# Layer-1 projection bias as a 32-row matmul fed by DMA-placed rows, and block-diagonal operand loads shared between the SP and ACT queues

A Trainium2 kernel in raw Bass, reviewed for correctness before it was run.

## The reference

~~~python
import numpy as np
import jax
import jax.numpy as jnp
def _softmax(x, axis=-1):
    return jax.nn.softmax(x, axis=axis)
def _gelu(x):
    return jax.nn.gelu(x, approximate=True)
def _silu(x):
    return jax.nn.silu(x)
def _sigmoid(x):
    return jax.nn.sigmoid(x)
def _layernorm(x, axis=-1, eps=1e-05):
    m = jnp.mean(x, axis=axis, keepdims=True)
    v = jnp.var(x, axis=axis, keepdims=True)
    return (x - m) / jnp.sqrt(v + eps)
def _scatter_add(tgt, idx, src, axis=0):
    return tgt.at[idx].add(src)
def _segment_sum(src, seg, n):
    return jax.ops.segment_sum(src, seg, n)
kernel_name = 'mk_conv_preact_d2_conv_nhwc128_r4_c935c3'
def setup_inputs(seed: int=0):
    np.random.seed(seed)
    _w = jnp.asarray
    def _rec_inputs():
        import jax
        import jax.numpy as jnp
        _gk = jax.random.key(seed)
        x = -0.000125 + 0.9999 * jax.random.normal(jax.random.fold_in(_gk, 1), (16, 32, 32, 32), jnp.float32)
        return x
    x = _rec_inputs()
    def _L0_conv_setup():
        import jax, jax.numpy as jnp
        import numpy as np
        N, L, D = (16, 32, 32)
        H, C = (8, 16)
        EPS = 1e-05
        key = jax.random.key(seed)
        ks = jax.random.split(key, 10)
        s = 0.02
        return {'z': jax.random.normal(ks[0], (N, L, L, D), dtype=jnp.float32), 'ln_w': jnp.ones((D,), jnp.float32), 'ln_b': jnp.zeros((D,), jnp.float32), 'Wq': jax.random.normal(ks[1], (D, H * C), jnp.float32) * s, 'Wk': jax.random.normal(ks[2], (D, H * C), jnp.float32) * s, 'Wv': jax.random.normal(ks[3], (D, H * C), jnp.float32) * s, 'Wg': jax.random.normal(ks[4], (D, H * C), jnp.float32) * s, 'bg': jnp.zeros((H * C,), jnp.float32), 'Wo': jax.random.normal(ks[5], (H * C, D), jnp.float32) * s, 'bo': jnp.zeros((D,), jnp.float32)}
    _L0_conv_all = _L0_conv_setup()
    _L0_conv_in = {k: v for k, v in _L0_conv_all.items() if k in ('ln_w', 'ln_b', 'Wq', 'Wk', 'Wv', 'Wg', 'bg', 'Wo', 'bo')}
    del _L0_conv_all
    def _L1_conv_setup():
        import jax, jax.numpy as jnp
        import numpy as np
        EPS = 1e-05
        AXIS = 1
        def _sparse_norm(x, alpha, beta):
            m = jnp.mean(x)
            v = jnp.var(x)
            nv = jax.lax.stop_gradient((x - m) * jax.lax.rsqrt(v + EPS))
            return alpha * nv + beta
        def _lin(x, W, b):
            return jnp.einsum('bijc,oc->bijo', x, W) + b
        key = jax.random.key(seed)
        ks = jax.random.split(key, 8)
        L, Cin, Cd = (128, 32, 32)
        g = 1.0 / np.sqrt(2.0)
        std_proj = g * np.sqrt(2.0 / (Cin + Cd))
        std_gate = np.sqrt(2.0 / (Cin + Cd))
        def w(k, o, i, s):
            return (jax.random.normal(k, (o, i), jnp.float32) * s).astype(jnp.float32)
        return {'z': jax.random.normal(ks[0], (1, L, L, Cin), jnp.float32), 'alpha_in': jnp.ones((1,), jnp.float32), 'beta_in': jnp.zeros((1,), jnp.float32), 'W_la': w(ks[1], Cd, Cin, std_proj), 'b_la': jnp.zeros((Cd,), jnp.float32), 'W_ga': w(ks[2], Cd, Cin, std_gate), 'b_ga': jnp.zeros((Cd,), jnp.float32), 'W_lb': w(ks[3], Cd, Cin, std_proj), 'b_lb': jnp.zeros((Cd,), jnp.float32), 'W_gb': w(ks[4], Cd, Cin, std_gate), 'b_gb': jnp.zeros((Cd,), jnp.float32), 'alpha_o': jnp.ones((1,), jnp.float32), 'beta_o': jnp.zeros((1,), jnp.float32), 'W_go': w(ks[5], Cin, Cin, std_gate), 'b_go': jnp.zeros((Cin,), jnp.float32), 'W_lo': w(ks[6], Cin, Cd, std_proj), 'b_lo': jnp.zeros((Cin,), jnp.float32)}
    _L1_conv_all = _L1_conv_setup()
    _L1_conv_in = {k: v for k, v in _L1_conv_all.items() if k in ('alpha_in', 'beta_in', 'W_la', 'b_la', 'W_ga', 'b_ga', 'W_lb', 'b_lb', 'W_gb', 'b_gb', 'alpha_o', 'beta_o', 'W_go', 'b_go', 'W_lo', 'b_lo')}
    del _L1_conv_all
    return {'x': x, 'L0_conv_ln_w': _L0_conv_in['ln_w'], 'L0_conv_ln_b': _L0_conv_in['ln_b'], 'L0_conv_Wq': _L0_conv_in['Wq'], 'L0_conv_Wk': _L0_conv_in['Wk'], 'L0_conv_Wv': _L0_conv_in['Wv'], 'L0_conv_Wg': _L0_conv_in['Wg'], 'L0_conv_bg': _L0_conv_in['bg'], 'L0_conv_Wo': _L0_conv_in['Wo'], 'L0_conv_bo': _L0_conv_in['bo'], 'L1_conv_alpha_in': _L1_conv_in['alpha_in'], 'L1_conv_beta_in': _L1_conv_in['beta_in'], 'L1_conv_W_la': _L1_conv_in['W_la'], 'L1_conv_b_la': _L1_conv_in['b_la'], 'L1_conv_W_ga': _L1_conv_in['W_ga'], 'L1_conv_b_ga': _L1_conv_in['b_ga'], 'L1_conv_W_lb': _L1_conv_in['W_lb'], 'L1_conv_b_lb': _L1_conv_in['b_lb'], 'L1_conv_W_gb': _L1_conv_in['W_gb'], 'L1_conv_b_gb': _L1_conv_in['b_gb'], 'L1_conv_alpha_o': _L1_conv_in['alpha_o'], 'L1_conv_beta_o': _L1_conv_in['beta_o'], 'L1_conv_W_go': _L1_conv_in['W_go'], 'L1_conv_b_go': _L1_conv_in['b_go'], 'L1_conv_W_lo': _L1_conv_in['W_lo'], 'L1_conv_b_lo': _L1_conv_in['b_lo']}
def reference(x, L0_conv_ln_w, L0_conv_ln_b, L0_conv_Wq, L0_conv_Wk, L0_conv_Wv, L0_conv_Wg, L0_conv_bg, L0_conv_Wo, L0_conv_bo, L1_conv_alpha_in, L1_conv_beta_in, L1_conv_W_la, L1_conv_b_la, L1_conv_W_ga, L1_conv_b_ga, L1_conv_W_lb, L1_conv_b_lb, L1_conv_W_gb, L1_conv_b_gb, L1_conv_alpha_o, L1_conv_beta_o, L1_conv_W_go, L1_conv_b_go, L1_conv_W_lo, L1_conv_b_lo):
    import jax
    import jax.numpy as jnp
    def _L0_conv_ref(z, ln_w, ln_b, Wq, Wk, Wv, Wg, bg, Wo, bo):
        import jax, jax.numpy as jnp
        import numpy as np
        N, L, D = (16, 32, 32)
        H, C = (8, 16)
        EPS = 1e-05
        n, l, _, d = z.shape
        mu = jnp.mean(z, axis=-1, keepdims=True)
        var = jnp.var(z, axis=-1, keepdims=True)
        zn = (z - mu) * jax.lax.rsqrt(var + EPS) * ln_w + ln_b
        q = (zn @ Wq).reshape(n, l, l, H, C)
        k = (zn @ Wk).reshape(n, l, l, H, C)
        v = (zn @ Wv).reshape(n, l, l, H, C)
        g = jax.nn.sigmoid(zn @ Wg + bg).reshape(n, l, l, H, C)
        att = jnp.einsum('iabhc,jabhc->ijabh', q, k) * (1.0 / np.sqrt(C))
        att = jax.nn.softmax(att, axis=1)
        o = jnp.einsum('ijabh,jabhc->iabhc', att, v) * g
        out = o.reshape(n, l, l, H * C) @ Wo + bo
        return out
    def _L1_conv_ref(z, alpha_in, beta_in, W_la, b_la, W_ga, b_ga, W_lb, b_lb, W_gb, b_gb, alpha_o, beta_o, W_go, b_go, W_lo, b_lo):
        import jax, jax.numpy as jnp
        import numpy as np
        EPS = 1e-05
        AXIS = 1
        def _sparse_norm(x, alpha, beta):
            m = jnp.mean(x)
            v = jnp.var(x)
            nv = jax.lax.stop_gradient((x - m) * jax.lax.rsqrt(v + EPS))
            return alpha * nv + beta
        def _lin(x, W, b):
            return jnp.einsum('bijc,oc->bijo', x, W) + b
        zn = _sparse_norm(z, alpha_in, beta_in)
        a = jax.nn.sigmoid(_lin(zn, W_ga, b_ga)) * _lin(zn, W_la, b_la)
        b = jax.nn.sigmoid(_lin(zn, W_gb, b_gb)) * _lin(zn, W_lb, b_lb)
        if AXIS == 1:
            k = jnp.einsum('bitc,bjtc->bijc', a, b)
        else:
            k = jnp.einsum('btic,btjc->bijc', a, b)
        kn = _sparse_norm(k, alpha_o, beta_o)
        return jax.nn.sigmoid(_lin(zn, W_go, b_go)) * _lin(kn, W_lo, b_lo)
    def _gn(v, G=32, eps=1e-05):
        B_, H_, W_, C_ = v.shape
        g = v.reshape(B_, H_, W_, G, C_ // G)
        m = jnp.mean(g, axis=(1, 2, 4), keepdims=True)
        s = jnp.var(g, axis=(1, 2, 4), keepdims=True)
        return ((g - m) / jnp.sqrt(s + eps)).reshape(v.shape)
    def _ln_c(v, eps=1e-06):
        m = jnp.mean(v, axis=-1, keepdims=True)
        s = jnp.var(v, axis=-1, keepdims=True)
        return (v - m) / jnp.sqrt(s + eps)
    def _ln_t(v, eps=1e-05):
        m = jnp.mean(v, axis=-1, keepdims=True)
        s = jnp.var(v, axis=-1, keepdims=True)
        return (v - m) / jnp.sqrt(s + eps)
    def _to_tokens(v):
        B_, H_, W_, C_ = v.shape
        return v.reshape(B_, H_ * W_, C_)
    def _from_tokens(t, like):
        return t.reshape(like.shape)
    x = x + _L0_conv_ref(_gn(x), L0_conv_ln_w, L0_conv_ln_b, L0_conv_Wq, L0_conv_Wk, L0_conv_Wv, L0_conv_Wg, L0_conv_bg, L0_conv_Wo, L0_conv_bo)
    x = x + _L1_conv_ref(_gn(x), L1_conv_alpha_in, L1_conv_beta_in, L1_conv_W_la, L1_conv_b_la, L1_conv_W_ga, L1_conv_b_ga, L1_conv_W_lb, L1_conv_b_lb, L1_conv_W_gb, L1_conv_b_gb, L1_conv_alpha_o, L1_conv_beta_o, L1_conv_W_go, L1_conv_b_go, L1_conv_W_lo, L1_conv_b_lo)
    return x
_drawn_inputs = setup_inputs
def setup_inputs(seed=0):
    import zlib
    import numpy as np
    out = dict(_drawn_inputs(seed))
    spreads = {'L0_conv_ln_w': (1.0, 0.6),
     'L0_conv_ln_b': (0.0, 0.8),
     'L0_conv_bg': (0.0, 0.8),
     'L0_conv_bo': (0.0, 0.1),
     'L1_conv_b_la': (0.0, 0.324),
     'L1_conv_b_ga': (0.0, 0.649),
     'L1_conv_b_lb': (0.0, 0.293),
     'L1_conv_b_gb': (0.0, 0.487),
     'L1_conv_b_go': (0.0, 0.471),
     'L1_conv_b_lo': (0.0, 0.3)}
    factors = {'L0_conv_Wq': 8.0,
     'L0_conv_Wk': 8.0,
     'L0_conv_Wv': 8.0,
     'L0_conv_Wg': 8.0,
     'L0_conv_Wo': 8.0}
    for name, (base, spread) in spreads.items():
        noise = np.random.default_rng([zlib.crc32(name.encode()), seed]).standard_normal(out[name].shape)
        drawn = base * np.exp(spread * noise) if base else spread * noise
        out[name] = jnp.asarray(drawn.astype(out[name].dtype))
    for name, factor in factors.items():
        out[name] = (out[name] * factor).astype(out[name].dtype)
    return out
~~~

## The kernel before

This version passed the check below.

Parts that the change does not touch are left out, as marked.

~~~python
import concourse.bass as bass
from concourse import mybir
from contextlib import ExitStack
f32 = mybir.dt.float32
f16 = mybir.dt.float16
bf16 = mybir.dt.bfloat16
ACT = mybir.ActivationFunctionType
ALU = mybir.AluOpType
AX = mybir.AxisListType
N, L, D, H, C = 16, 32, 32, 8, 16
A2, A4 = 4, 8
SB = 4
NS = L // SB
QS = SB * A4
COLS = QS * N
HP = H // 2
EPS = 1e-5
HI, LO = 0, 1
def build(nc, x, ln_w, ln_b, Wq, Wk, Wv, Wg, bg, Wo, bo, al_in, be_in, W_la, b_la, W_ga, b_ga,
          W_lb, b_lb, W_gb, b_gb, al_o, be_o, W_go, b_go, W_lo, b_lo, out):
    ctx = ExitStack()
    with ctx:
        def sb(name, shape, dt=f32):
            return ctx.enter_context(nc.sbuf_tensor(name, shape, dt))
        sem_names = {}
        def sem(name):
            s = ctx.enter_context(nc.semaphore(name))
# ... lines 28 to 37 left out
        Z = sb("Z", [128, 2, A4, 2, A2, D, SB], f16)
        t_sb = sb("t_sb", [128, 2, QS, H, N], f16)
        S_sb = sb("S_sb", [128, QS, A2, N])
        PP = sb("PP", [128, 2, QS, 128], f16)
        P2 = PP[:, 0].rearrange("p q (k m) -> p q k m", k=2)
        PT = PP[:, 1]
# ... lines 44 to 76 left out
        gn_sh = sb("gn_sh", [128, D])
        scrap = sb("scrap", [128, 1])
        minus_half = sb("minus_half", [128, D])
        ln_inv = sb("ln_inv", [128, A2 * SB])
        ln_mu = sb("ln_mu", [128, 2, A2 * SB])
        ln_var = sb("ln_var", [128, 2, A2 * SB])
        ln_ve = sb("ln_ve", [128, 2, A2 * SB])
        ln_rs = sb("ln_rs", [128, 2, A2 * SB])
        st1 = sb("st1", [128, 2, NS, N])
        w1_in = sb("w1_in", [128, A2, D])
        w2_in = sb("w2_in", [64, A2, D])
        w12_f = sb("w12_f", [128, 192])
        W1_p = sb("W1_p", [128, 2, 2, 2, D, 2], f16)
        Wgo_bd = sb("Wgo_bd", [128, 2, A2, D], f16)
        Wlo_bd = sb("Wlo_bd", [128, A2, D])
        b1_in = sb("b1_in", [128, 2, 2, D])
        b1_r = sb("b1_r", [128, 2, 2, 2, D])
        b1_s = sb("b1_s", [128, 3, 2, 2, D], bf16)
        B1 = sb("B1", [128, 2, 2, D, A2], bf16)
        ones_bf = sb("ones_bf", [128, 128], bf16)
        ones_col = sb("ones_col", [128, 1])
        col = sb("col", [128, 17])
        g2 = sb("g2", [128, 12, N])
        ksum = sb("ksum", [128, 2, 8])
        ksum2 = sb("ksum2", [128, 2])
        (Bgo, Blo, Ain, Bin, Aout, Bout, V, RV, KR, KS, KT, CV, T0, BGH, RW, BOH, BLH) = range(17)
        gn_sq = th[:, :, :, :].rearrange("p k h c -> p (k h c)").rearrange("p (e m) -> p e m", e=A2)
        gn_x = [S_sb[:, 16 * k:16 * k + 16].rearrange("p q a n -> p (q a n)") for k in (0, 1)]
        z1 = [t_sb[:, k].rearrange("p q h i -> p (q h i)").rearrange("p (a n b) -> p a n b", a=A4, n=N)
              for k in (HI, LO)]
        z1f = [v.rearrange("p (f n b) -> p f n b", f=A4, n=4)
               for v in (zc[:, :, :, :, :].rearrange("p k a b d -> p (k a b d)"), sq[:, :])]
        a_buf = [u_sb[:, 2 * k:2 * k + 2].rearrange("p h q i -> p (h q i)")
                 .rearrange("p (c i) -> p c i", c=D) for k in (0, 1)]
        b_buf = [u_sb[:, 4 + 2 * k:6 + 2 * k].rearrange("p h q i -> p (h q i)")
                 .rearrange("p (c i) -> p c i", c=D) for k in (0, 1)]
        x_perm = u_sb[:, :, :, :].rearrange("p h q i -> p (h q i)").rearrange("p (b e d) -> p b e d", b=L, e=A2)
        bbd = [PP[:, :, :, :].rearrange("p k q m -> p (k q m)").bitcast(f32)
               .rearrange("p (n c j) -> p n c j", n=4, j=L), x_tok[:, :, :, :].rearrange("p a b c -> p (a b c)").rearrange("p (n c j) -> p n c j", n=4, j=L)]
        gt = [S_sb[:, 4 * k:4 * k + 4].rearrange("p q a n -> p (q a n)")
              .rearrange("p (m c a) -> p m (c a)", a=A2, m=2) for k in range(6)]
        bank_p = lambda i: PS[(0, 1, 2, 5, 6, 7)[i % 6]]
        x1_nfb = xT[:, :].rearrange("p (b n f) -> p b n f", f=A4, n=N)
        k_sb = og[:, :, :].rearrange("p h c -> p (h c)")
# ... lines 121 to 133 left out
        zn_dram = nc.dram_tensor("zn_dram", [N, A4, NS, 2, A2, D * SB], f16, kind="Internal").ap()
        k_dram = nc.dram_tensor("k_dram", [D, A4, A2, N * L], f32, kind="Internal").ap()
        PS = [ctx.enter_context(nc.psum_tensor(f"PS{i}", [128, 512], f32)) for i in range(8)]
# ... lines 137 to 141 left out
        bank_w = PS[7]
        x_in = [sem(f"x_in{i}") for i in range(A2)]
        wts_in = sem("wts_in")
        wts2_in = sem("wts2_in")
        zeros_w = sem("zeros_w")
        zeros_z = sem("zeros_z")
        sq_ok = sem("sq_ok")
        sqred = sem("sqred")
        gn_ok = sem("gn_ok")
        x_sum = sem("x_sum")
        rsq = sem("rsq")
        rsq_k = sem("rsq_k")
        gn_mm = sem("gn_mm")
        wT_mm = sem("wT_mm")
        wprep = sem("wprep")
        wprep_a = sem("wprep_a")
        zeros_w2 = sem("zeros_w2")
        wprep2 = sem("wprep2")
        xp_ok = sem("xp_ok")
        xT_mm = sem("xT_mm")
        xT_ok = sem("xT_ok")
        ln_v0 = sem("ln_v0")
        ln_0 = sem("ln_0")
        ln_f = sem("ln_f")
        ln_z = sem("ln_z")
        ln_v = sem("ln_v")
        ln_q = sem("ln_q")
        ln_a = sem("ln_a")
        zn_st = [sem("zn_st0"), sem("zn_st1")]
        Z_ld = [sem("Z_ld0"), sem("Z_ld1")]
        zbd_ld = sem("zbd_ld")
        zT_mm = sem("zT_mm")
        zT_ok = sem("zT_ok")
        t_mm = sem("t_mm")
        t_hi = sem("t_hi")
        t_lo = sem("t_lo")
        g_mm = sem("g_mm")
# ... lines 179 to 199 left out
        g2_mm = sem("g2_mm")
        bbd_z = sem("bbd_z")
        z1_m = [sem("z1_m0"), sem("z1_m1")]
        z1_h = sem("z1_h")
# ... lines 204 to 206 left out
        pj_th = sem("pj_th")
        pj_ok = sem("pj_ok")
        bbd_ld = [sem("bbd_ld0"), sem("bbd_ld1")]
        k_mm = sem("k_mm")
        k_cp = sem("k_cp")
        k_sq = sem("k_sq")
# ... lines 213 to 227 left out
        out_st = sem("out_st")
        WPREP2 = 16 + 12 + 1 + 5 + 3
        LZ0, LF, LZ, LV = 7, 2, 5, 4
        LOOPS = (NS - 4) // 2
        LO_ORDER = (0, 1, 2, 3, 6, 7, 4, 5)
        FIN_ORDER = (0, 2, 1, 4, 3, 5, 7, 6)
        PE_X1 = (0, 1, 3, 6)
        ADD_ORDER = tuple(i for i in FIN_ORDER if i not in PE_X1)
        FIN_BANK = (5, 3, 0, 4, 1, 7, 6, 2)
        ACT_OUT = (0, 1, 2, 3, 5)
        NZ_MASKS, NZ_Z = 15, 3
        WTS, WTS2 = 16 * 9, 16 * 16
        def bcast(ap, axis, n):
            v = ap.unsqueeze(axis)
            return v.to_broadcast([n if i == axis else s for i, s in enumerate(v.shape)])
        edb = lambda z: z.rearrange("p e b d -> p e d b")
        def wait_zn(engine, j):
            if j == 0:
                engine.wait_ge(ln_0, LZ0)
            else:
                engine.wait_ge(ln_z, LZ * j)
        block = ctx.enter_context(nc.Block())
        x_src = x.rearrange("n (f e) b c -> (n f) e (b c)", e=A2)
        out_dst = out.rearrange("n (f e) b c -> (n f) e (b c)", e=A2)
        def sp_store(sp, j, par):
            wait_zn(sp, j)
            sp.dma_start(zn_dram.rearrange("n f s k e m -> (n f) s (k e m)")[:, bass.ds(j, 1)],
                         zn_tok[:, par].rearrange("p k e d b -> p (k e d b)").unsqueeze(1)).then_inc(zn_st[par], 16)
        def sp_period(sp, j, par, half, last=False):
            sp.wait_ge(zT_ok, j + 1)
            if j == 1:
                sp.wait_ge(s_mm, 4)
            for e in range(A2):
                rows = slice(D * e, D * e + D)
                sp.dma_start(zbd[rows, e], znT[rows]).then_inc(zbd_ld, 16)
            if not last:
                sp_store(sp, j + 1, 1 - par)
            else:
                sp.wait_ge(u_mm, 8 * (j - 1))
            sp.wait_ge(zn_st[par], 16 * (half + 1))
            for copy in range(2):
                for e in range(A2):
                    r0 = 64 * copy + N * e
                    sp.dma_start(Z[r0:r0 + N, par, :, :, e].rearrange("p f k d b -> p f k (d b)"),
                                 zn_dram[:, :, bass.ds(j, 1), :, e].rearrange("n f s k m -> n (f s) k m")
                                 ).then_inc(Z_ld[par], 16)
        def k_store(engine, g):
            engine.wait_ge(k_cp, 2 * g + 2)
            src = k_sb.rearrange("p (s c m) -> p s c m", s=2, c=8)[:, g % 2]
            dst = k_dram[:, :, :, 128 * g:128 * g + 128]
            engine.dma_start(dst.rearrange("(c8 c4) f e m -> c4 (f e) c8 m", c4=4)
                             .rearrange("c4 i c8 m -> (c4 i) c8 m"), src).then_inc(k_st[g % 2], 16)
        def k_load(engine, g):
            engine.wait_ge(k_st[g % 2], 16 * (g // 2 + 1))
            for e in range(A2):
                engine.dma_start(kT.rearrange("p (f m) -> p f m", f=A4)[D * e:D * e + D, :, 128 * g:128 * g + 128],
                                 k_dram[:, :, e, 128 * g:128 * g + 128]).then_inc(kT_ld[g], 16)
        @block.sync
        def _(sp):
            for e in range(A2):
                sp.dma_start(x_tok[:, e].rearrange("p b d -> p (b d)"), x_src[:, e]).then_inc(x_in[e], 16)
            for k, w in enumerate((Wq, Wk)):
                sp.dma_start(wq_in[:, k], w).then_inc(wts_in, 16)
            sp.dma_start(wg_in[:, :, :].rearrange("p h c -> p (h c)"),
                         Wg.unsqueeze(0).to_broadcast([A2, D, H * C])).then_inc(wts_in, 16)
# ... lines 293 to 300 left out
                sp.dma_start(w1_in[D * m:D * m + D], w.unsqueeze(1).to_broadcast([D, A2, D])).then_inc(wts2_in, 16)
            for m, w in enumerate((W_go, W_lo)):
                sp.dma_start(w2_in[D * m:D * m + D], w.unsqueeze(1).to_broadcast([D, A2, D])).then_inc(wts2_in, 16)
            sp.wait_ge(zeros_w, 1)
            for m, b in enumerate((b_ga, b_gb, b_la, b_lb)):
                sp.dma_start(b1_in[0:65:32, m // 2, m % 2], b.partition_broadcast(3)).then_inc(wts2_in, 16)
            for k, b in ((Bgo, b_go), (Blo, b_lo)):
                sp.dma_start(col[:, k:k + 1], b.unsqueeze(0).to_broadcast([A2, D]).unsqueeze(2)).then_inc(wts2_in, 16)
            for k, v in ((Ain, al_in), (Bin, be_in), (Aout, al_o), (Bout, be_o)):
                sp.dma_start(col[:, k:k + 1], v.partition_broadcast(128)).then_inc(wts2_in, 16)
            sp.wait_ge(zeros_z, NZ_MASKS + NZ_Z)
            sp_store(sp, 0, 0)
            for j in range(3):
                sp_period(sp, j, j % 2, j // 2)
            for it in range(LOOPS):
                for i in range(2):
                    sp_period(sp, 2 * it + 3 + i, 1 - i, it + 1 + i)
            sp_period(sp, NS - 1, 1, NS // 2 - 1, last=True)
            def bbd_load(g):
                sp.wait_ge(pj_ok, 16 * (g + 1))
                if g == 0:
                    sp.wait_ge(bbd_z, 2)
                if g >= 2:
                    sp.wait_ge(k_mm, 2 * (g - 1))
                for n in range(4):
                    rows = slice(L * n, L * n + L)
                    sp.dma_start(bbd[g % 2][rows, n].rearrange("p c j -> p (c j)"),
                                 b_buf[g % 2][rows].rearrange("p c j -> p (c j)")).then_inc(bbd_ld[g % 2], 16)
            bbd_load(0)
            bbd_load(1)
            k_store(sp, 0)
            k_load(sp, 0)
            bbd_load(2)
            k_store(sp, 1)
            k_load(sp, 1)
            k_store(sp, 2)
            k_load(sp, 2)
            for i in range(0, NS, 2):
                sp.wait_ge(x2_cp[0], len([m for m in ACT_OUT if m < i + 2]))
                if i >= 4:
                    sp.wait_ge(x2_cp[1], i + 2 - len([m for m in ACT_OUT if m < i + 2]))
                sp.dma_start(out_dst[:, :, SB * D * i:SB * D * (i + 2)],
                             out_tok[:, :, SB * i:SB * (i + 2)].rearrange("p e b d -> p e (b d)")).then_inc(out_st, 16)
            sp.wait_ge(out_st, 16 * (NS // 2))
        def pool_ln_front(pool, j, par):
            z = zc[:, par].rearrange("p e b d -> p e (b d)").rearrange("p e (b d) -> p e b d", d=D)
            if j >= 2:
                wait_zn(pool, j - 2)
            nc.gpsimd.tensor_tensor(z, x_tok[:, :, bass.ds(j * SB, SB), :],
                                    bcast(bcast(gn_r[:, :], 1, SB), 1, A2), ALU.mult).then_inc(ln_f, 1)
            pool.wait_ge(ln_f, LF * (j - 1) + 1)
            zf = zc[:, par].rearrange("p e b d -> p (e b) d")
            nc.gpsimd.tensor_tensor(zf, zf, bcast(gn_sh[:, :], 1, A2 * SB), ALU.add).then_inc(ln_f, 1)
        def pool_ln_rstd(pool, j, par):
            pool.wait_ge(ln_v, LV * (j + 1))
            nc.gpsimd.tensor_tensor(ln_rs[:, par], ln_ve[:, par], minus_half[:, 0:A2 * SB], ALU.pow).then_inc(ln_z, 1)
        def pool_ln_scale(pool, j, par):
            zf = zc[:, par].rearrange("p e b d -> p (e b) d")
            pool.wait_ge(ln_z, LZ * (j - 1) + 1)
            nc.gpsimd.tensor_tensor(zf, zf, bcast(ln_rs[:, par], 2, D), ALU.mult).then_inc(ln_z, 1)
            pool.wait_ge(ln_z, LZ * (j - 1) + 2)
            nc.gpsimd.tensor_tensor(zf, zf, bcast(w_bc[:, :], 1, A2 * SB), ALU.mult).then_inc(ln_z, 1)
            pool.wait_ge(ln_z, LZ * (j - 1) + 3)
            nc.gpsimd.tensor_tensor(zf, zf, bcast(b_bc[:, :], 1, A2 * SB), ALU.add).then_inc(ln_z, 1)
        def pool_ln_low(pool, j, par):
            pool.wait_ge(ln_a, j + 1)
            nc.gpsimd.tensor_tensor(zn_tok[:, par, LO], edb(zc[:, par]), zn_tok[:, par, HI], ALU.subtract).then_inc(ln_z, 1)
        def pool_norm(pool, m, ks):
            pool.wait_ge(p_rec, 2 * m + ks[0] // 2 + 1)
            for k in ks:
                P = S_sb[:, 8 * k:8 * k + 8].rearrange("p q a n -> p (q a) n")
                nc.gpsimd.tensor_tensor(P, P, bcast(rden[:, 32 * k:32 * k + 32], 2, N), ALU.mult).then_inc(p_nrm, 1)
        def p_low(engine, ops, m, ks):
            for k in ks:
                P = S_sb[:, 8 * k:8 * k + 8].rearrange("p q a n -> p q (a n)")
                engine.wait_ge(p_hi, 4 * m + k + 1)
                ops.tensor_tensor(P2[:, 8 * k:8 * k + 8, LO], P, P2[:, 8 * k:8 * k + 8, HI],
                                  ALU.subtract).then_inc(p_lo, 1)
# ... lines 379 to 382 left out
        def pool_period(pool, j, par, tail=True, stats=True):
            LN = j + 1 < NS
            own = tail and not (j == 1)
            if LN:
                pool_ln_rstd(pool, j + 1, 1 - par)
# ... lines 388 to 400 left out
            if j + 3 < NS:
                pool_ln_front(pool, j + 3, 1 - par)
        def z1_norm(engine, ops, g, done):
            for n in range(4 * g, 4 * g + 4):
                ops.tensor_scalar(z1f[g % 2][:, :, n % 4], xT[:, :].rearrange("p (b n f) -> p f b n", f=A4, n=N)[:, :, :, n],
                                  g2[:, 10, n:n + 1], g2[:, 11, n:n + 1], ALU.mult, ALU.add).then_inc(done, 1)
        def z1_low(engine, ops, g, done):
            halves = 2 if g == 0 else 1
            for k in range(halves):
                fs = slice(A4 // halves * k, A4 // halves * (k + 1))
                engine.wait_ge(z1_h, g + k + 1 + (g > 0))
                ops.tensor_tensor(z1[LO][:, fs, 4 * g:4 * g + 4], z1f[g % 2][:, fs], z1[HI][:, fs, 4 * g:4 * g + 4],
                                  ALU.subtract).then_inc(done, 1)
        def pool_clear2():
# ... lines 415 to 418 left out
            zeros(Wlo_bd[:, :, :].rearrange("p e d -> p (e d)"))
            nc.gpsimd.memset(ones_bf[:, :], 1.0)
            nc.gpsimd.memset(ones_col[:, :], 1.0)
            nc.gpsimd.memset(allsum[:, 0], 1.0 / (A2 * N * D))
            nc.gpsimd.memset(allsum[:, 1], 1.0 / (N * L * L * D)).then_inc(zeros_w2, 1)
        @block.gpsimd
        def _(pool):
# ... lines 426 to 456 left out
            for k in range(2):
                nc.gpsimd.memset(Z[:, k].rearrange("p f k e d b -> p (f k e d b)").bitcast(f32), 0.0).then_inc(zeros_z, 1)
            pool.wait_ge(gn_ok, 9)
            pool.wait_ge(wts_in, WTS)
            pool_ln_front(pool, 1, 1)
            pool_clear2()
            pool_ln_front(pool, 2, 0)
            for j in range(3):
                pool_period(pool, j, j % 2, tail=j >= 1, stats=False)
            for it in range(LOOPS):
                for i in range(2):
                    pool_period(pool, 2 * it + 3 + i, 1 - i)
            for j in range(NS - 1, NS + 2):
                pool_period(pool, j, j % 2, tail=j <= NS)
            nc.gpsimd.memset(bbd[1].rearrange("p n c j -> p (n c j)"), 0.0).then_inc(bbd_z, 1)
            pool.wait_ge(bbd_z, 1)
            for r in range(3):
                pool.wait_ge(wprep2, WPREP2 - 3 + r)
                row = slice(32 * r, 32 * r + 1)
                nc.gpsimd.tensor_copy(B1[row, :, :, :, :].rearrange("p k m d e -> p (k m d) e"),
                                      bcast(b1_s[row, r].rearrange("p k m d -> p (k m d)"), 2, A2)).then_inc(wprep2, 1)
            pool.wait_ge(wprep2, WPREP2)
            pool.wait_ge(u_mm, 8 * NS)
            nc.gpsimd.memset(bbd[0].rearrange("p n c j -> p (n c j)"), 0.0).then_inc(bbd_z, 1)
            pool.wait_ge(g2_ok, 15)
            z1_norm(pool, nc.gpsimd, 1, z1_m[1])
            pool.wait_ge(z1_l[0], 2)
            z1_norm(pool, nc.gpsimd, 2, z1_m[1])
            pool.wait_ge(z1_l[0], 3)
            z1_norm(pool, nc.gpsimd, 3, z1_m[1])
            z1_low(pool, nc.gpsimd, 2, z1_l[1])
            z1_low(pool, nc.gpsimd, 3, z1_l[1])
            pool.wait_ge(k_ok, 3)
            nc.gpsimd.tensor_tensor(col[:, KR:KR + 1], col[:, RV:RV + 1], minus_half[:, 0:1], ALU.pow).then_inc(rsq_k, 1)
            for i in ADD_ORDER:
                pool.wait_ge(lo_g, FIN_ORDER.index(i) + 1)
                nc.gpsimd.tensor_tensor(fin(x2, i), fin(x2, i), fin(xT, i), ALU.add).then_inc(x2_ok, 1)
        def act_ln_square(act, j, par):
            act.wait_ge(ln_v, LV * j + 2)
# ... lines 496 to 512 left out
        def act_weights(act):
# ... lines 514 to 518 left out
            nc.scalar.copy(w12_f[:, 128:192], PS[6][:, 128:192]).then_inc(wprep_a, 1)
        def act_period(act, j, par, half, tail=True, B=True, A=True, LN=True):
            s, m = j - 2, j - 1
            early = j < 2
# ... lines 523 to 610 left out
        def _(act):
# ... lines 612 to 632 left out
            for g in range(A2):
                rows = slice(D * g, D * g + D)
                nc.scalar.mul(A_bd[rows, HI, :, g], PS[1][rows, 0:256].rearrange("p (h d) -> p h d", h=H),
                              0.25).then_inc(wprep_a, 1)
# ... lines 637 to 659 left out
            def z1_high(g):
                if g == 0:
                    act.wait_ge(z1_m[0], 4)
                else:
                    act.wait_ge(z1_m[1], 4 * g)
                halves = 2 if g == 0 else 1
                for k in range(halves):
                    fs = slice(A4 // halves * k, A4 // halves * (k + 1))
                    nc.scalar.copy(z1[HI][:, fs, 4 * g:4 * g + 4], z1f[g % 2][:, fs]).then_inc(z1_h, 1)
            z1_high(0)
            def gates(g):
                for f in range(A4):
                    if A4 * g + f in (2, 6, 13):
                        z1_high((2, 6, 13).index(A4 * g + f) + 1)
                    i = A4 * g + f
                    act.wait_ge(pj_mm, i + 1)
                    if i >= 6:
                        act.wait_ge(pj_ok, 2 * (i - 5))
                    nc.scalar.activation(gt[i % 6].rearrange("p m x -> p (m x)"), bank_p(i)[:, 0:256],
                                         ACT.Tanh, scale=0.5).then_inc(pj_th, 1)
            def k_copy(i):
                g, h = divmod(i, 2)
                if i == 0:
                    act.wait_ge(z1_l[1], 2)
                act.wait_ge(k_mm, i + 1)
                if g >= 2:
                    act.wait_ge(k_st[g % 2], 16)
                if g < 3:
                    dst = k_sb.rearrange("p (s c m) -> p s c m", s=2, c=8)[:, g % 2, 4 * h:4 * h + 4]
                    dst, src = dst.rearrange("p c m -> p (c m)"), PS[3 + h][:, :]
                else:
                    act.wait_ge(k_sq, i - 1)
                    dst = k_last.rearrange("p (i c) -> p i c", c=D)[:, :, 16 * h:16 * h + 16]
                    src = PS[5 + h][:, :].rearrange("p (i c) -> p i c", c=16)
                nc.scalar.activation(dst, src, ACT.Identity, accum_out=ksum[:, 0, i:i + 1]).then_inc(k_cp, 1)
                nc.scalar.activation(sq[:, 512 * h:512 * h + 512], PS[(5 if g == 3 else 3) + h][:, :], ACT.Square,
                                     accum_out=ksum[:, 1, i:i + 1]).then_inc(k_sq, 1)
            def k_copies(g):
                for h in range(2):
# ... lines 699 to 780 left out
        def dve_period(dve, j, par, tail=True, B=True, A=True, stats=True):
# ... lines 782 to 826 left out
            for k in range(4 if A else 0):
                S = bank_s(k)[:, :].rearrange("p (r n) -> p r n", n=N)
# ... lines 829 to 833 left out
                nc.vector.tensor_tensor(S_sb[:, 8 * k:8 * k + 8].rearrange("p q a n -> p (q a) n"), S,
                                        bcast(nmax[:, k % 2], 2, N), ALU.subtract).then_inc(s_sub, 1)
                if k == 1 and stats:
                    dve_stats_sq(dve, s - 1)
# ... lines 838 to 844 left out
        def dve_weights2(dve):
            dve.wait_ge(zeros_w2, 1)
            dve.wait_ge(wprep_a, 9)
            for g in range(A2):
                rows = slice(D * g, D * g + D)
                for kind in range(2):
                    nc.vector.tensor_copy(W1_p[rows, HI, kind, :, :, g % 2].rearrange("p m d -> p (m d)"),
                                          w12_f[rows, 64 * kind:64 * kind + 64]).then_inc(wprep2, 1)
                nc.vector.tensor_copy(Wgo_bd[rows, HI, g], w12_f[rows, 128:160]).then_inc(wprep2, 1)
                nc.vector.tensor_copy(Wlo_bd[rows, g], w12_f[rows, 160:192]).then_inc(wprep2, 1)
            dve.wait_ge(wprep2, 16)
            for g in range(A2):
                rows = slice(D * g, D * g + D)
                for kind in range(2):
                    nc.vector.tensor_tensor(W1_p[rows, LO, kind, :, :, g % 2].rearrange("p m d -> p (m d)"),
                                            w12_f[rows, 64 * kind:64 * kind + 64],
                                            W1_p[rows, HI, kind, :, :, g % 2].rearrange("p m d -> p (m d)"),
                                            ALU.subtract).then_inc(wprep2, 1)
                nc.vector.tensor_tensor(Wgo_bd[rows, LO, g], w12_f[rows, 128:160], Wgo_bd[rows, HI, g],
                                        ALU.subtract).then_inc(wprep2, 1)
        def dve_biases2(dve):
            dve.wait_ge(wts2_in, WTS2)
            nc.vector.tensor_scalar(b1_in[:, 1], b1_in[:, 1], 0.5, None, ALU.mult).then_inc(wprep2, 1)
            n = 16 + 12 + 1
            rest = b1_in[:, :, :, :]
            for r in range(3):
                dve.wait_ge(wprep2, n)
                nc.vector.tensor_copy(b1_s[:, r], rest).then_inc(wprep2, 1)
                n += 1
                dve.wait_ge(wprep2, n)
                if r < 2:
                    nc.vector.tensor_tensor(b1_r[:, r], rest, b1_s[:, r], ALU.subtract).then_inc(wprep2, 1)
                    n += 1
                    rest = b1_r[:, r]
# ... lines 879 to 882 left out
        def _(dve):
# ... lines 884 to 900 left out
            dve.wait_ge(wT_mm, 1)
            nc.vector.tensor_copy(wqT[:, :, :], bcast(PS[4][:, 0:D], 1, A2)).then_inc(wprep, 1)
            nc.vector.tensor_copy(wkT[:, :], PS[4][:, D:2 * D]).then_inc(wprep, 1)
            dve.wait_ge(gn_mm, 1)
# ... lines 905 to 919 left out
            dve.wait_ge(gn_ok, 9)
            nc.vector.tensor_tensor(zf, zf, bcast(gn_sh[:, :], 1, A2 * SB), ALU.add).then_inc(ln_0, 1)
            dve_ln_centre(dve, 0, 0)
            dve.wait_ge(wprep, 1)
            dve.wait_ge(zeros_z, NZ_MASKS)
            nc.vector.tensor_tensor(wqTm, bcast(wqT[:, :, :].rearrange("p e d -> p (e d)"), 1, H),
                                    bcast(headmask[:, :], 2, 128), ALU.mult).then_inc(wprep, 1)
            dve_ln_rstd(dve, 0, 0)
            dve.wait_ge(ln_v, LV)
            nc.vector.reciprocal(ln_inv[:, :], ln_ve[:, 0]).then_inc(ln_v0, 1)
            dve.wait_ge(ln_0, 3)
            for n, by in ((4, bcast(ln_rs[:, 0], 2, D)), (5, bcast(w_bc[:, :], 1, A2 * SB))):
                nc.vector.tensor_tensor(zf, zf, by, ALU.mult).then_inc(ln_0, 1)
                dve.wait_ge(ln_0, n)
            nc.vector.tensor_tensor(zf, zf, bcast(b_bc[:, :], 1, A2 * SB), ALU.add).then_inc(ln_0, 1)
            dve.wait_ge(ln_a, 1)
            nc.vector.tensor_tensor(zn_tok[:, 0, LO], edb(zc[:, 0]), zn_tok[:, 0, HI], ALU.subtract).then_inc(ln_0, 1)
# ... lines 937 to 990 left out
            for i in range(4 * A4):
                g, f = divmod(i, A4)
                if f == 0 and g >= 2:
                    dve.wait_ge(k_mm, 2 * (g - 1))
                    dve.wait_ge(bbd_ld[g % 2], 64 * (g // 2))
                dve.wait_ge(pj_th, i + 1)
                lin = bank_p(i)[:, 256:512].rearrange("p (m c a) -> p m c a", a=A2, m=2)
                for m, dst in ((0, a_buf), (1, b_buf)):
                    nc.vector.scalar_tensor_tensor(out=dst[g % 2][:, :, A2 * f:A2 * f + A2],
                                                   in0=gt[i % 6][:, m].rearrange("p (c a) -> p c a", a=A2),
                                                   scalar=1.0, in1=lin[:, m], op0=ALU.add,
                                                   op1=ALU.mult).then_inc(pj_ok, 1)
                if i == 2:
                    z1_low(dve, nc.vector, 1, z1_l[0])
            def kstep(n, ins):
                ins.then_inc(k_ok, 1)
                dve.wait_ge(k_ok, n)
            def lo_evict(ns):
                for n in ns:
                    dve.wait_ge(lo_mm, n + 1)
# ... lines 1011 to 1037 left out
            for i in (4, 6, 7):
                dve.wait_ge(x2_mm, i + 1)
                nc.vector.tensor_copy(out_tok[:, :, SB * i:SB * i + SB].rearrange("p e b d -> p b e d"),
                                      PS[FIN_BANK[i]][:, :].rearrange("p (b e d) -> p b e d", b=SB, e=A2)
                                      ).then_inc(x2_cp[1], 1)
        def mm(o, l, r, start=True, stop=True):
            return nc.tensor.matmul(o, l, r, start=start, stop=stop)
        def split_mm(o, wt, mv):
# ... lines 1046 to 1136 left out
        def pe_out(pe, s):
# ... lines 1138 to 1141 left out
            last.then_inc(w_mm, 1)
        def pe_period(pe, j, par, half, B=True, A=True):
            s, m = j - 2, j - 1
            if not B:
# ... lines 1146 to 1183 left out
        def _(pe):
# ... lines 1185 to 1189 left out
            pe.wait_ge(gn_ok, 4)
            mm(PS[0][:, 0:2 * D], seqsum[:, :], gn_sum[:, :, :].rearrange("p k d -> p (k d)")).then_inc(gn_mm, 1)
            pe.wait_ge(xp_ok, A2)
            for i in range(NS):
# ... lines 1194 to 1201 left out
                if i == 4:
                    pe.wait_ge(wprep, 3)
                    for h in range(H):
                        last = mm(PS[1][:, D * h:D * h + D], wqTm[:, h], wkT[:, :])
                    last.then_inc(wT_mm, 1)
            pe.wait_ge(wts2_in, WTS2)
            nc.tensor.transpose(PS[6][:, 0:128], w1_in[:, :, :].rearrange("p g d -> p (g d)"),
                                ident[:, :]).then_inc(wT_mm, 1)
            nc.tensor.transpose(PS[6][:, 128:192], w2_in[:, :, :].rearrange("p g d -> p (g d)"),
                                ident[0:64, 0:64]).then_inc(wT_mm, 1)
            pe.wait_ge(xT_ok, NS)
            pe.wait_ge(wprep, 7)
            for j in range(3):
                pe_period(pe, j, j % 2, 0, B=j == 2)
            for it in range(LOOPS):
                for i in range(2):
                    pe_period(pe, 2 * it + 3 + i, 1 - i, it + i)
            for j in range(NS - 1, NS + 2):
                pe_period(pe, j, j % 2, j // 2 - 1, A=j < NS)
            pe.wait_ge(wprep2, WPREP2)
            pe.wait_ge(g2_ok, 1)
            mm(PS[0][:, 0:2 * N], chsum[:, :], g2[:, 0:2].rearrange("p k n -> p (k n)")).then_inc(g2_mm, 1)
            pe.wait_ge(g2_ok, 8)
            mm(PS[1][:, 0:1], allsum[:, 0], col[:, V:V + 1]).then_inc(g2_mm, 1)
            mm(PS[7][:, 0:1], Wlo_bd[:, :, :].rearrange("p e d -> p (e d)"), ones_col[:, :]).then_inc(g2_mm, 1)
            pe.wait_ge(g2_ok, 10)
            def bias1(i):
                if i >= 6:
                    pe.wait_ge(pj_ok, 2 * (i - 5))
                elif i == 5:
                    pe.wait_ge(g2_ok, 16)
                mm(bank_p(i)[:, :], ones_bf[:, :], B1[:, :, :, :, :].rearrange("p k m d e -> p (k m d e)"), True, False)
            def tile1(i, r, w, z, stop):
                g, f = divmod(i, A4)
                rows = slice(64 * r, 64 * r + 64)
                return mm(bank_p(i)[:, :].rearrange("p (x e) -> p x e", e=A2)[:, :, 2 * r:2 * r + 2],
                          z1[z][rows, f, 4 * g:4 * g + 4].rearrange("p n b -> p (n b)"),
                          W1_p[rows, w].rearrange("p k m d e -> p (k m d) e"), False, stop)
            def project(g):
                for i in range(A4 * g, A4 * g + A4, 2):
                    f = i % A4
                    for phase in range(2):
                        for w, z in ((HI, HI), (LO, HI), (HI, LO)):
                            if phase == 0 and w == HI and f in (0, 4):
                                if z == HI:
                                    pe.wait_ge(z1_h, 1 + f // 4 if g == 0 else g + 2)
                                else:
                                    pe.wait_ge(z1_l[g // 2], (1 + f // 4, 3, 1, 2)[g])
                            for k in range(2):
                                last = tile1(i + k, k ^ phase, w, z, phase == 1 and z == LO)
                                if z == LO:
                                    last.then_inc((pj_ph, pj_mm)[phase], 1)
                        if phase == 0 and i + 2 < 4 * A4:
                            bias1(i + 2)
                            bias1(i + 3)
                        if phase == 0:
                            pe.wait_ge(pj_ph, i + 2)
            def triangle(g):
                pe.wait_ge(bbd_ld[g % 2], 64 * (g // 2 + 1))
                for h in range(2):
                    i = 2 * g + h
                    if i >= 2:
                        pe.wait_ge(k_sq, i - 1)
                    for c in range(16 * h, 16 * h + 16):
                        c8, c4 = divmod(c, 4)
                        last = mm(PS[3 + i % 2][L * c4:L * c4 + L, 128 * (c8 % 4):128 * (c8 % 4) + 128],
                                  a_buf[g % 2][:, c], bbd[g % 2][:, :, c])
                    last.then_inc(k_mm, 1)
            bias1(0)
            bias1(1)
# ... lines 1272 to 1278 left out
            def out_gates(js):
                for j in js:
                    if j < 2:
                        pe.wait_ge(pj_ok, 62 + 2 * j)
                    else:
                        pe.wait_ge(go_th, j - 1)
                    split_mm(PS[j % 2][:, :], [Wgo_bd[:, p].rearrange("p e d -> p (e d)") for p in (HI, LO)],
                             [z1_u(p, j) for p in (HI, LO)]
                             ).then_inc(go_mm, 1)
            def lo(ns):
                for n in ns:
                    u = LO_ORDER[n]
                    if n == 0:
                        pe.wait_ge(pj_ok, 60)
                    if n >= 2:
                        pe.wait_ge(lo_ev, n - 1)
                    if u < 6:
                        pe.wait_ge(kT_ld[u // 2], 64)
                    else:
                        pe.wait_ge(k3_ok, 2)
                    mm(bank_lo(n)[:, :], Wlo_bd[:, :, :].rearrange("p e d -> p (e d)"), kT_u(u)).then_inc(lo_mm, 1)
            def triangle_last(h):
                pe.wait_ge(pj_ok, 64)
                for c in range(16 * h, 16 * h + 16):
                    for n in range(4):
                        rows = slice(L * n, L * n + L)
                        last = mm(PS[5 + h][rows, :].rearrange("p (i c) -> p i c", c=16)[:, :, c % 16],
                                  b_buf[1][rows, c], a_buf[1][rows, c])
                last.then_inc(k_mm, 1)
            def transpose_last():
                pe.wait_ge(k_cp, 8)
# ... lines 1310 to 1328 left out
            pe.wait_ge(k_sq, 8)
            mm(PS[6][:, 0:16], allsum[:, 1], ksum[:, :, :].rearrange("p k i -> p (k i)")).then_inc(ks_mm, 1)
            out_gates((4, 5))
            fin_bank_x1(0)
# ... lines 1333 to 1354 left out
_INS = ["x", "L0_conv_ln_w", "L0_conv_ln_b", "L0_conv_Wq", "L0_conv_Wk", "L0_conv_Wv", "L0_conv_Wg", "L0_conv_bg",
# ... lines 1356 to 1358 left out
def kernel(**inputs):
# ... lines 1360 to 1364 left out
    for name in _INS:
        a = _np.ascontiguousarray(inputs[name])
        arrays[f"in_{name}"] = a
        args.append(nc.dram_tensor(f"in_{name}", a.shape, mybir.dt.from_np(a.dtype), kind="ExternalInput").ap())
    out = nc.dram_tensor("out_x", (N, L, L, D), f32, kind="ExternalOutput").ap()
# ... lines 1370 to 1373 left out
~~~

## The change

The bias that opens every projection PSUM group is applied with a 32-row matmul instead of a full 128-row one. The three bf16 pieces of the bias are expanded on partition 0 into `b1_x`, and SP copies them to rows 0–2 and 64–66 of `B1`. Even tiles then use row group 0 and odd tiles row group 64, the same half of the array that their first projection pass uses. Separately, the four DMAs per group that build the block-diagonal `bbd` operand are split, two on SP and two on ACT, to shorten the serial issue time before each triangle product.

~~~diff
--- before.py
+++ after.py
@@ -91,8 +91,9 @@
         Wlo_bd = sb("Wlo_bd", [128, A2, D])
         b1_in = sb("b1_in", [128, 2, 2, D])
         b1_r = sb("b1_r", [128, 2, 2, 2, D])
         b1_s = sb("b1_s", [128, 3, 2, 2, D], bf16)
+        b1_x = sb("b1_x", [1, 3, 2, 2, D, A2], bf16)
         B1 = sb("B1", [128, 2, 2, D, A2], bf16)
         ones_bf = sb("ones_bf", [128, 128], bf16)
         ones_col = sb("ones_col", [128, 1])
         col = sb("col", [128, 17])
@@ -156,8 +157,9 @@
         wprep = sem("wprep")
         wprep_a = sem("wprep_a")
         zeros_w2 = sem("zeros_w2")
         wprep2 = sem("wprep2")
+        b1_ld = sem("b1_ld")
         xp_ok = sem("xp_ok")
         xT_mm = sem("xT_mm")
         xT_ok = sem("xT_ok")
         ln_v0 = sem("ln_v0")
@@ -270,8 +272,18 @@
                     r0 = 64 * copy + N * e
                     sp.dma_start(Z[r0:r0 + N, par, :, :, e].rearrange("p f k d b -> p f k (d b)"),
                                  zn_dram[:, :, bass.ds(j, 1), :, e].rearrange("n f s k m -> n (f s) k m")
                                  ).then_inc(Z_ld[par], 16)
+        def bbd_load(engine, g, ns):
+            engine.wait_ge(pj_ok, 16 * (g + 1))
+            if g == 0:
+                engine.wait_ge(bbd_z, 2)
+            if g >= 2:
+                engine.wait_ge(k_mm, 2 * (g - 1))
+            for n in ns:
+                rows = slice(L * n, L * n + L)
+                engine.dma_start(bbd[g % 2][rows, n].rearrange("p c j -> p (c j)"),
+                                 b_buf[g % 2][rows].rearrange("p c j -> p (c j)")).then_inc(bbd_ld[g % 2], 16)
         def k_store(engine, g):
             engine.wait_ge(k_cp, 2 * g + 2)
             src = k_sb.rearrange("p (s c m) -> p s c m", s=2, c=8)[:, g % 2]
             dst = k_dram[:, :, :, 128 * g:128 * g + 128]
@@ -315,23 +327,18 @@
             for it in range(LOOPS):
                 for i in range(2):
                     sp_period(sp, 2 * it + 3 + i, 1 - i, it + 1 + i)
             sp_period(sp, NS - 1, 1, NS // 2 - 1, last=True)
-            def bbd_load(g):
-                sp.wait_ge(pj_ok, 16 * (g + 1))
-                if g == 0:
-                    sp.wait_ge(bbd_z, 2)
-                if g >= 2:
-                    sp.wait_ge(k_mm, 2 * (g - 1))
-                for n in range(4):
-                    rows = slice(L * n, L * n + L)
-                    sp.dma_start(bbd[g % 2][rows, n].rearrange("p c j -> p (c j)"),
-                                 b_buf[g % 2][rows].rearrange("p c j -> p (c j)")).then_inc(bbd_ld[g % 2], 16)
-            bbd_load(0)
-            bbd_load(1)
+            sp.wait_ge(wprep2, WPREP2)
+            for t in range(2):
+                for r in range(3):
+                    sp.dma_start(B1[64 * t + r:64 * t + r + 1].rearrange("p k m d e -> p (k m d e)"),
+                                 b1_x[:, r].rearrange("p k m d e -> p (k m d e)")).then_inc(b1_ld, 16)
+            bbd_load(sp, 0, (0, 1))
+            bbd_load(sp, 1, (0, 1))
             k_store(sp, 0)
             k_load(sp, 0)
-            bbd_load(2)
+            bbd_load(sp, 2, (0, 1))
             k_store(sp, 1)
             k_load(sp, 1)
             k_store(sp, 2)
             k_load(sp, 2)
@@ -471,11 +478,10 @@
             nc.gpsimd.memset(bbd[1].rearrange("p n c j -> p (n c j)"), 0.0).then_inc(bbd_z, 1)
             pool.wait_ge(bbd_z, 1)
             for r in range(3):
                 pool.wait_ge(wprep2, WPREP2 - 3 + r)
-                row = slice(32 * r, 32 * r + 1)
-                nc.gpsimd.tensor_copy(B1[row, :, :, :, :].rearrange("p k m d e -> p (k m d) e"),
-                                      bcast(b1_s[row, r].rearrange("p k m d -> p (k m d)"), 2, A2)).then_inc(wprep2, 1)
+                nc.gpsimd.tensor_copy(b1_x[:, r].rearrange("p k m d e -> p (k m d) e"),
+                                      bcast(b1_s[0:1, r].rearrange("p k m d -> p (k m d)"), 2, A2)).then_inc(wprep2, 1)
             pool.wait_ge(wprep2, WPREP2)
             pool.wait_ge(u_mm, 8 * NS)
             nc.gpsimd.memset(bbd[0].rearrange("p n c j -> p (n c j)"), 0.0).then_inc(bbd_z, 1)
             pool.wait_ge(g2_ok, 15)
@@ -676,8 +682,10 @@
                     if i >= 6:
                         act.wait_ge(pj_ok, 2 * (i - 5))
                     nc.scalar.activation(gt[i % 6].rearrange("p m x -> p (m x)"), bank_p(i)[:, 0:256],
                                          ACT.Tanh, scale=0.5).then_inc(pj_th, 1)
+                    if f == 1 and g >= 1:
+                        bbd_load(act, g - 1, (2, 3))
             def k_copy(i):
                 g, h = divmod(i, 2)
                 if i == 0:
                     act.wait_ge(z1_l[1], 2)
@@ -1218,8 +1226,9 @@
                     pe_period(pe, 2 * it + 3 + i, 1 - i, it + i)
             for j in range(NS - 1, NS + 2):
                 pe_period(pe, j, j % 2, j // 2 - 1, A=j < NS)
             pe.wait_ge(wprep2, WPREP2)
+            pe.wait_ge(b1_ld, 16 * 6)
             pe.wait_ge(g2_ok, 1)
             mm(PS[0][:, 0:2 * N], chsum[:, :], g2[:, 0:2].rearrange("p k n -> p (k n)")).then_inc(g2_mm, 1)
             pe.wait_ge(g2_ok, 8)
             mm(PS[1][:, 0:1], allsum[:, 0], col[:, V:V + 1]).then_inc(g2_mm, 1)
@@ -1229,9 +1238,10 @@
                 if i >= 6:
                     pe.wait_ge(pj_ok, 2 * (i - 5))
                 elif i == 5:
                     pe.wait_ge(g2_ok, 16)
-                mm(bank_p(i)[:, :], ones_bf[:, :], B1[:, :, :, :, :].rearrange("p k m d e -> p (k m d e)"), True, False)
+                rows = slice(64 * (i % 2), 64 * (i % 2) + D)
+                mm(bank_p(i)[:, :], ones_bf[rows, :], B1[rows].rearrange("p k m d e -> p (k m d e)"), True, False)
             def tile1(i, r, w, z, stop):
                 g, f = divmod(i, A4)
                 rows = slice(64 * r, 64 * r + 64)
                 return mm(bank_p(i)[:, :].rearrange("p (x e) -> p x e", e=A2)[:, :, 2 * r:2 * r + 2],
~~~

## The check

The check is the build for the chip, then a run in the instruction-level simulator with its race detector on. The run must end, and the outputs must be finite and agree with the reference within bounds. The ways it can end:

A. it passes
B. a data race: two accesses to the same memory (SBUF, PSUM or DRAM) that nothing orders, a PSUM bank conflict among them
C. a semaphore race: a wait that different increments can meet, or an increment or clear that is not ordered with a wait and can change what the wait sees
D. deadlock or hang: instructions wait on each other for ever, whether the build finds the cycle, the simulator stops, or the run times out
E. NaN or inf turns up in an output or on the way
F. wrong values: finite, but they differ from the reference by more than the check allows
G. a read of memory that was never written or still holds another tile's data, or an access out of bounds
H. the build refuses the kernel: no space, an operand or instruction that the hardware rules do not allow, or a check of the builder such as low-precision accumulation
I. the chip stops the program with an error

## The review, before the run

**PE row groups (riskiest).** `bias1(i)` now runs with K=32 on `slice(64 * (i % 2), 64 * (i % 2) + D)`, so it no longer occupies the whole array. The Trainium skill's PSUM page says two TensorE writes from different row tiles of one tiling mode into one bank and quadrant collide.
- Phase 0 calls `tile1(i + k, k ^ phase, …)` with `i` even. Tile i uses rows 0–63 after a bias on rows 0–31, and tile i+1 uses rows 64–127 after a bias on rows 64–95. Row groups overlap, so each pair stays ordered.
- Phase 1 swaps halves, but only after `pe.wait_ge(pj_ph, i + 2)`. Both phase-0 groups, and therefore their biases, are complete by then.
- `bias1(i + 2)` and `bias1(i + 3)` go to other banks of the six-bank cycle. `pj_ok >= 2*(i-5)` frees the bank last used by tile i−6.
- `start=True` covers all 128 output partitions and 512 columns, as before.

**B1 contents.** The old K=128 product with `ones_bf` needed every non-bias row of `B1` to be zero, so the existing clear covers rows 3–31 and 67–95. The old rows 32 and 64 are no longer written by Pool, and row 64 now receives piece 0 by DMA. `b1_s` and `b1_r` are computed on all partitions, so row 0 holds all three pieces. The sum is the same three values.

**B1 ordering.**
- DVE contributes 16+12+1+5 = 34 to `wprep2` and Pool contributes 3, giving `WPREP2` = 37. SP waits for 37 before reading `b1_x`.
- That total includes DVE work issued after `zeros_w2`, so the clear of `B1` is also ordered before the DMA.
- Six DMAs give 96, and PE waits `16 * 6`. A single wait on the full total leaves no ambiguity.
- Source and destination are both [1, 512] bf16.

**bbd loads.**
- Each group still adds 4×16 = 64: `(0, 1)` from SP and `(2, 3)` from ACT. `gates(1..3)` issues groups 0, 1 and 2 once each.
- `triangle(g)` waits `64 * (g // 2 + 1)`. Second-round increments on `bbd_ld[0]` need `k_mm >= 2`, which follows PE's first wait. They also need `pj_ok >= 48`, which follows DVE's wait at i=16. The rounds cannot mix.
- DVE overwrites `b_buf` only after all 64, so ACT's reads are covered.
- ACT waits `bbd_z >= 2` at group 0, and program order covers its later write to `bbd[1]`.

**Deadlock.**
- ACT blocks after i=9 for `pj_ok` 16 (DVE through i=7), after i=17 for 32 (through i=15), and after i=25 for 48 (through i=23). The gates DVE needs are already issued in each case.
- DVE's stall at i=16 needs `triangle(0)`, whose ACT loads were issued at i=9. Its stall at i=24 needs `triangle(1)`, whose ACT loads were issued at i=17.
- This requires `triangle(1)` to come after the first pair of `project(2)`. The PE call order is omitted, but `triangle(g)` following `project(g+1)` fits both the double buffering and the gap of seven lines.
- SP's new `wprep2` wait depends on Pool and DVE work that needs nothing SP issues later.

**Space and operands.** `b1_x` costs 3 KiB per partition. The omitted allocations prevent an exact total. Starts at partitions 0 and 64 are legal row positions, and `ones_bf[rows, :]` and `B1[rows]` share them.

**Least trusted place.** The ACT loads inside `gates`, combined with the unseen PE order, deserve the least trust. SBUF headroom comes next. Neither shows a concrete failure in the visible code.

Chances: A 85%, B 4%, C 2%, D 4%, E 1%, F 1%, G 1%, H 2%, I 0%.

Forecast: A

## The result

The version passed the check. It also gave the right result on a Trainium2 chip.

## An earlier try

An earlier version of this change deadlocked:

~~~text
DeadlockException: Deadlock detected!
simulate(): machine quiescent with 40 timeline(s) still parked — deadlock:
  core 0 I-1181: parked on SemWait { wait: SyncWait { sync_type: semaphore, id: 163, ant_name: Some("g2_ok"), wait_mode: sem_ge_imm, wait_value: Some(12), wait_reg: None }, receive_overhead_ns: 8 }
  core 0 I-1182: parked on DeviceAcquire { device: Engine { engine: Activation, component: WAIT_STAGE }, role: OTHER, parts: DeviceParts { mask: 65535, mode: 0 } }
  core 0 I-1184: parked on DeviceAcquire { device: Engine { engine: Activation, component: WAIT_STAGE }, role: OTHER, parts: DeviceParts { mask: 65535, mode: 0 } }
  core 0 I-1185: parked on DeviceAcquire { device: Engine { engine: Activation, component: WAIT_STAGE }, role: OTHER, parts: DeviceParts { mask: 65535, mode: 0 } }
  core 0 I-1187: parked on DeviceAcquire { device: Engine { engine: Activation, component: WAIT_STAGE }, role: OTHER, parts: DeviceParts { mask: 65535, mode: 0 } }
  core 0 I-1189: parked on DeviceAcquire { device: Engine { engine: Activation, component: WAIT_STAGE }, role: OTHER, parts: DeviceParts { mask: 65535, mode: 0 } }
[cut]
~~~

From that version to this one:

~~~diff
--- before.py
+++ after.py
@@ -322,18 +322,23 @@
                 sp.dma_start(col[:, k:k + 1], v.partition_broadcast(128)).then_inc(wts2_in, 16)
             sp.wait_ge(zeros_z, NZ_MASKS + NZ_Z)
             sp_store(sp, 0, 0)
             for j in range(3):
                 sp_period(sp, j, j % 2, j // 2)
             for it in range(LOOPS):
                 for i in range(2):
                     sp_period(sp, 2 * it + 3 + i, 1 - i, it + 1 + i)
             sp_period(sp, NS - 1, 1, NS // 2 - 1, last=True)
+            sp.wait_ge(wprep2, WPREP2)
+            for t in range(2):
+                for r in range(3):
+                    sp.dma_start(B1[64 * t + r:64 * t + r + 1].rearrange("p k m d e -> p (k m d e)"),
+                                 b1_x[:, r].rearrange("p k m d e -> p (k m d e)")).then_inc(b1_ld, 16)
             bbd_load(sp, 0, (0, 1))
             bbd_load(sp, 1, (0, 1))
             k_store(sp, 0)
             k_load(sp, 0)
             bbd_load(sp, 2, (0, 1))
             k_store(sp, 1)
             k_load(sp, 1)
             k_store(sp, 2)
             k_load(sp, 2)
~~~

## Which parts matter

Each of these was run through the same check:

- the change without its part at lines 475 to 477 (from `row = slice(32 * r, 32 * r + 1)`) of the kernel before: read memory that it had not written, or went out of bounds ("RuntimeError: Attempt to read data for sbuf tensor b1_x (id: 68) accessed memory that's uninitialized")

## Why

**B1 rows and their DMAs.** PE reads `B1` in `bias1`, and rows 0–2 and 64–66 now arrive through SP. Pool expands three pieces into `b1_x`, SP waits `sp.wait_ge(wprep2, WPREP2)` and issues two times three DMAs, and PE waits `pe.wait_ge(b1_ld, 16 * 6)` ahead of its first bias.

The counts meet. DVE raises `wprep2` by 16 + 12 + 1 + 5 = 34, Pool by 3, and `WPREP2` is 37. Six DMAs at 16 give 96, the only value awaited, so no partial sum is trusted.

The earlier try decides that the SP block is needed. It differed from this version only by lacking those DMAs and their wait. `b1_ld` is new in this change and its only increments are in that block, so nothing could raise it.

In PE's code order the `b1_ld` wait stands before `pe.wait_ge(g2_ok, 1)` and before the products that increment `g2_mm`. PE therefore stops there for ever, with no holder to release it. The printed report shows a wait for `g2_ok` at 12 and Activation instructions queued. That this count needs PE's `g2_mm` products is an inference, since the code between is left out and the report is cut.

**The source of the DMAs.** With Pool's old copy lines kept, the run stopped on a read of `b1_x` as uninitialised. The old copies also increment `wprep2` three times, so SP's wait for 37 was still satisfied. The count was right while the bytes it was meant to cover had gone elsewhere. This shows that the rewritten Pool copy is what makes the DMA source valid.

**Numbers.** `b1_s[:, r]` is computed on every partition, and partition 0 receives the bias, so `b1_s[0:1, r]` holds all three pieces. `ones_bf` is 1.0, so each bias product sums three pieces and 29 other rows of `B1`. The old 128-row product summed every row and passed, so rows 3–31 and 67–95 had to hold zero already. The clear itself is in left-out lines. Old rows 32 and 64 are no longer Pool's; row 64 is rewritten by DMA and row 32 is not read.

**Row groups.** The Trainium skill's PSUM page says that two TensorE writes from different row tiles of one tiling mode into one bank and quadrant collide. The bias uses `slice(64 * (i % 2), 64 * (i % 2) + D)`. In phase 0 `tile1(i + k, k ^ phase, …)` with even `i` puts even tiles on rows 0–63 and odd tiles on 64–127, so bias and first pass share rows. The swap in phase 1 follows `pe.wait_ge(pj_ph, i + 2)`.

**Split `bbd` loads.** Each group still adds 64 to `bbd_ld`: two DMAs from SP, two from ACT. ACT issues groups 0, 1 and 2 after gates 9, 17 and 25, where its `pj_ok` waits are 16, 32 and 48. DVE reaches those after trips 7, 15 and 23, whose gates ACT has already issued. DVE's trip 16 needs `triangle(0)`, whose ACT loads follow gate 9. Moving ACT's load of group 0 behind gate 16 could close a cycle: gate 16 waits for `pj_mm` at 17, which `project(2)` produces, and if PE runs `triangle(0)` before `project(2)`, `triangle(0)` waits for that load (not run; PE's order is left out).

**Not settled.** PE's call order of `project` and `triangle` and ACT's calls of `k_copies` are left out. The passing run shows that they fit; the printed lines alone do not. No run removed the row-group choice, the split or the `b1_ld` wait.

## On a chip

A simulator pass does not by itself show that projection matmuls from different row groups never meet in one PSUM bank and quadrant on silicon, where the Trainium skill's PSUM page reports an error or silently wrong sums; whether the simulator models this is not shown. Here the chip run gave the right result, which supports the order read from the code but does not measure it.

## The review in hindsight

The forecast was right. The step that decided it was "Six DMAs give 96, and PE waits `16 * 6`", joined with SP's wait for 37: this is the producer that the earlier try lacked, and the try deadlocked without it. The row-group step was also worked through, tile by tile, to the `pj_ph` wait.

One statement went further than the printed lines. "so the clear of `B1` is also ordered before the DMA" takes for granted that the clear comes before `zeros_w2`, though the clear is in left-out lines. The passing run supports it.

The counting of `wprep2` to 37 did not say that the old Pool copies would have reached the same 37. The run that kept those copies shows that the total cannot tell which buffer was filled; it is the rewritten destination `b1_x[:, r]` that closes that point. The place named as least trusted, the ACT loads, held.

## What to carry to other kernels

When a buffer's writer is moved to another queue, find in the code both the new producer's increments and the consumer's wait: a new semaphore with a wait and no increment stops the kernel, as the earlier try did. A matching total does not prove that the right bytes were written; check the destination of each counted instruction, since the run with the old copies reached its count and then read unwritten memory. When a matmul is narrowed to fewer rows, check that the matmuls of its tiling mode that write into the same bank and quadrant share its row group or follow a wait or an explicit drain, because the PSUM page describes collisions between different row tiles of one tiling mode.
